# Gate logits of the routing step: the per-tile products and sums divided between the vector and scalar engines, with their semaphore counts and buffers

A Trainium2 kernel in raw Bass, reviewed for correctness before it was run.

## The reference

~~~python
import numpy as np
import jax
import jax.numpy as jnp
def _softmax(x, axis=-1):
    return jax.nn.softmax(x, axis=axis)
def _gelu(x):
    return jax.nn.gelu(x, approximate=True)
def _silu(x):
    return jax.nn.silu(x)
def _sigmoid(x):
    return jax.nn.sigmoid(x)
def _layernorm(x, axis=-1, eps=1e-05):
    m = jnp.mean(x, axis=axis, keepdims=True)
    v = jnp.var(x, axis=axis, keepdims=True)
    return (x - m) / jnp.sqrt(v + eps)
def _scatter_add(tgt, idx, src, axis=0):
    return tgt.at[idx].add(src)
def _segment_sum(src, seg, n):
    return jax.ops.segment_sum(src, seg, n)
kernel_name = 'mk_adj_ffn_d2_adj_r2_1c24be'
def setup_inputs(seed: int=0):
    np.random.seed(seed)
    _w = jnp.asarray
    def _rec_inputs():
        import jax
        import jax.numpy as jnp
        _gk = jax.random.key(seed)
        x = -0.0005207 + 1.001 * jax.random.normal(jax.random.fold_in(_gk, 1), (4096, 128), jnp.float32)
        _a = jax.random.bernoulli(jax.random.fold_in(_gk, 2), 0.000488281, (4096, 4096))
        _a = jnp.logical_or(_a, jnp.swapaxes(_a, -1, -2))
        _a = jnp.logical_or(_a, jnp.eye(4096, dtype=bool))
        _af = _a.astype(jnp.float32)
        _af = _af * jax.random.uniform(jax.random.fold_in(_gk, 3), (4096, 4096), jnp.float32, 0.05, 1)
        adj = _af
        return (x, adj)
    x, adj = _rec_inputs()
    def _L0_gnn_setup():
        import jax, jax.numpy as jnp
        import numpy as np
        THRESH = 1e-06
        EPS = 1e-08
        LN_EPS = 1e-05
        def _layer(h, M, W_in, b_in, W_out, b_out, W_self, b_self, gamma, beta):
            A = M / (jnp.sum(M, axis=0, keepdims=True) + EPS)
            mask = A > THRESH
            W = jnp.where(mask, A, 0.0)
            T = h @ W_in + b_in
            weighted_sum = jnp.einsum('ji,jd->id', W, T)
            weight_sum = jnp.sum(W, axis=0)
            has_edge = jnp.any(mask, axis=0)
            agg = jnp.where(has_edge[:, None], weighted_sum / (weight_sum[:, None] + EPS), T)
            agg = agg @ W_out + b_out
            out = agg + (h @ W_self + b_self)
            mu = jnp.mean(out, axis=-1, keepdims=True)
            var = jnp.mean(jnp.square(out - mu), axis=-1, keepdims=True)
            out = (out - mu) * jax.lax.rsqrt(var + LN_EPS) * gamma + beta
            return out
        key = jax.random.key(seed)
        ks = jax.random.split(key, 16)
        N, D_IN, D_H, D_OUT = (4096, 128, 256, 128)
        s = 0.05
        return {'node_features': jax.random.normal(ks[0], (N, D_IN), jnp.float32), 'mobility_matrix': jax.random.uniform(ks[1], (N, N), jnp.float32), 'W_in1': jax.random.normal(ks[2], (D_IN, D_H)) * s, 'b_in1': jnp.zeros((D_H,)), 'W_out1': jax.random.normal(ks[3], (D_H, D_H)) * s, 'b_out1': jnp.zeros((D_H,)), 'W_self1': jax.random.normal(ks[4], (D_IN, D_H)) * s, 'b_self1': jnp.zeros((D_H,)), 'g1': jnp.ones((D_H,)), 'be1': jnp.zeros((D_H,)), 'W_in2': jax.random.normal(ks[5], (D_H, D_OUT)) * s, 'b_in2': jnp.zeros((D_OUT,)), 'W_out2': jax.random.normal(ks[6], (D_OUT, D_OUT)) * s, 'b_out2': jnp.zeros((D_OUT,)), 'W_self2': jax.random.normal(ks[7], (D_H, D_OUT)) * s, 'b_self2': jnp.zeros((D_OUT,)), 'g2': jnp.ones((D_OUT,)), 'be2': jnp.zeros((D_OUT,))}
    _L0_gnn_all = _L0_gnn_setup()
    _L0_gnn_in = {k: v for k, v in _L0_gnn_all.items() if k in ('W_in1', 'b_in1', 'W_out1', 'b_out1', 'W_self1', 'b_self1', 'g1', 'be1', 'W_in2', 'b_in2', 'W_out2', 'b_out2', 'W_self2', 'b_self2', 'g2', 'be2')}
    del _L0_gnn_all
    def _L0_ffn_setup():
        import math
        import jax, jax.numpy as jnp
        import numpy as np
        CAPACITY_FACTOR = 1.25
        key = jax.random.key(seed)
        ks = jax.random.split(key, 5)
        B, L, D, F, E = (8, 4096, 128, 512, 8)
        h = jax.random.normal(ks[0], (B, L, D), dtype=jnp.float32)
        gate_w = jax.random.normal(ks[1], (D, E), dtype=jnp.float32) * 0.02
        gate_b = jnp.zeros((E,), dtype=jnp.float32)
        w1 = jax.random.normal(ks[2], (E, D, F), dtype=jnp.float32) * (1.0 / math.sqrt(D))
        b1 = jnp.zeros((E, F), dtype=jnp.float32)
        w2 = jax.random.normal(ks[3], (E, F, D), dtype=jnp.float32) * (1.0 / math.sqrt(F))
        b2 = jnp.zeros((E, D), dtype=jnp.float32)
        return {'h': h, 'gate_w': gate_w, 'gate_b': gate_b, 'w1': w1, 'b1': b1, 'w2': w2, 'b2': b2}
    _L0_ffn_all = _L0_ffn_setup()
    _L0_ffn_in = {k: v for k, v in _L0_ffn_all.items() if k in ('gate_w', 'gate_b', 'w1', 'b1', 'w2', 'b2')}
    del _L0_ffn_all
    def _L1_gnn_setup():
        import jax, jax.numpy as jnp
        import numpy as np
        N = 5000
        F = 128
        key = jax.random.key(seed)
        k1, k2 = jax.random.split(key)
        x = jax.random.normal(k1, (N, F), dtype=jnp.float32)
        A = jax.random.uniform(k2, (N, N), dtype=jnp.float32)
        W = jnp.ones((F,), dtype=jnp.float32)
        return {'input': x, 'A': A, 'W': W}
    _L1_gnn_all = _L1_gnn_setup()
    _L1_gnn_in = {k: v for k, v in _L1_gnn_all.items() if k in ('W',)}
    del _L1_gnn_all
    def _L1_ffn_setup():
        import jax, jax.numpy as jnp
        import numpy as np
        B, T, IN_DIM = (64, 128, 128)
        HID, OUT_DIM = (256, 128)
        N_LAYERS, N_EXPERTS, N_SHARED = (2, 16, 1)
        key = jax.random.key(seed)
        ks = jax.random.split(key, 10)
        s = 0.02
        x = jax.random.normal(ks[0], (B, T, IN_DIM), dtype=jnp.float32)
        route_id = jax.random.randint(ks[1], (B,), 0, N_EXPERTS)
        Wi = jax.random.normal(ks[2], (HID, IN_DIM), dtype=jnp.float32) * s
        bi = jnp.zeros((HID,), dtype=jnp.float32)
        Wr = jax.random.normal(ks[3], (N_LAYERS, N_EXPERTS, HID, HID), dtype=jnp.float32) * s
        br = jax.random.normal(ks[4], (N_LAYERS, N_EXPERTS, HID), dtype=jnp.float32) * s
        Ws = jax.random.normal(ks[5], (N_LAYERS, N_SHARED, HID, HID), dtype=jnp.float32) * s
        bs = jax.random.normal(ks[6], (N_LAYERS, N_SHARED, HID), dtype=jnp.float32) * s
        Wo = jax.random.normal(ks[7], (OUT_DIM, HID), dtype=jnp.float32) * s
        bo = jnp.zeros((OUT_DIM,), dtype=jnp.float32)
        return {'x': x, 'route_id': route_id, 'Wi': Wi, 'bi': bi, 'Wr': Wr, 'br': br, 'Ws': Ws, 'bs': bs, 'Wo': Wo, 'bo': bo}
    _L1_ffn_all = _L1_ffn_setup()
    _L1_ffn_in = {k: v for k, v in _L1_ffn_all.items() if k in ('route_id', 'Wi', 'bi', 'Wr', 'br', 'Ws', 'bs', 'Wo', 'bo')}
    del _L1_ffn_all
    return {'x': x, 'adj': adj, 'L0_gnn_W_in1': _L0_gnn_in['W_in1'], 'L0_gnn_b_in1': _L0_gnn_in['b_in1'], 'L0_gnn_W_out1': _L0_gnn_in['W_out1'], 'L0_gnn_b_out1': _L0_gnn_in['b_out1'], 'L0_gnn_W_self1': _L0_gnn_in['W_self1'], 'L0_gnn_b_self1': _L0_gnn_in['b_self1'], 'L0_gnn_g1': _L0_gnn_in['g1'], 'L0_gnn_be1': _L0_gnn_in['be1'], 'L0_gnn_W_in2': _L0_gnn_in['W_in2'], 'L0_gnn_b_in2': _L0_gnn_in['b_in2'], 'L0_gnn_W_out2': _L0_gnn_in['W_out2'], 'L0_gnn_b_out2': _L0_gnn_in['b_out2'], 'L0_gnn_W_self2': _L0_gnn_in['W_self2'], 'L0_gnn_b_self2': _L0_gnn_in['b_self2'], 'L0_gnn_g2': _L0_gnn_in['g2'], 'L0_gnn_be2': _L0_gnn_in['be2'], 'L0_ffn_gate_w': _L0_ffn_in['gate_w'], 'L0_ffn_gate_b': _L0_ffn_in['gate_b'], 'L0_ffn_w1': _L0_ffn_in['w1'], 'L0_ffn_b1': _L0_ffn_in['b1'], 'L0_ffn_w2': _L0_ffn_in['w2'], 'L0_ffn_b2': _L0_ffn_in['b2'], 'L1_gnn_W': _L1_gnn_in['W'], 'L1_ffn_route_id': _L1_ffn_in['route_id'], 'L1_ffn_Wi': _L1_ffn_in['Wi'], 'L1_ffn_bi': _L1_ffn_in['bi'], 'L1_ffn_Wr': _L1_ffn_in['Wr'], 'L1_ffn_br': _L1_ffn_in['br'], 'L1_ffn_Ws': _L1_ffn_in['Ws'], 'L1_ffn_bs': _L1_ffn_in['bs'], 'L1_ffn_Wo': _L1_ffn_in['Wo'], 'L1_ffn_bo': _L1_ffn_in['bo']}
def reference(x, adj, L0_gnn_W_in1, L0_gnn_b_in1, L0_gnn_W_out1, L0_gnn_b_out1, L0_gnn_W_self1, L0_gnn_b_self1, L0_gnn_g1, L0_gnn_be1, L0_gnn_W_in2, L0_gnn_b_in2, L0_gnn_W_out2, L0_gnn_b_out2, L0_gnn_W_self2, L0_gnn_b_self2, L0_gnn_g2, L0_gnn_be2, L0_ffn_gate_w, L0_ffn_gate_b, L0_ffn_w1, L0_ffn_b1, L0_ffn_w2, L0_ffn_b2, L1_gnn_W, L1_ffn_route_id, L1_ffn_Wi, L1_ffn_bi, L1_ffn_Wr, L1_ffn_br, L1_ffn_Ws, L1_ffn_bs, L1_ffn_Wo, L1_ffn_bo):
    import jax
    import jax.numpy as jnp
    def _L0_gnn_ref(node_features, mobility_matrix, W_in1, b_in1, W_out1, b_out1, W_self1, b_self1, g1, be1, W_in2, b_in2, W_out2, b_out2, W_self2, b_self2, g2, be2):
        import jax, jax.numpy as jnp
        import numpy as np
        THRESH = 1e-06
        EPS = 1e-08
        LN_EPS = 1e-05
        def _layer(h, M, W_in, b_in, W_out, b_out, W_self, b_self, gamma, beta):
            A = M / (jnp.sum(M, axis=0, keepdims=True) + EPS)
            mask = A > THRESH
            W = jnp.where(mask, A, 0.0)
            T = h @ W_in + b_in
            weighted_sum = jnp.einsum('ji,jd->id', W, T)
            weight_sum = jnp.sum(W, axis=0)
            has_edge = jnp.any(mask, axis=0)
            agg = jnp.where(has_edge[:, None], weighted_sum / (weight_sum[:, None] + EPS), T)
            agg = agg @ W_out + b_out
            out = agg + (h @ W_self + b_self)
            mu = jnp.mean(out, axis=-1, keepdims=True)
            var = jnp.mean(jnp.square(out - mu), axis=-1, keepdims=True)
            out = (out - mu) * jax.lax.rsqrt(var + LN_EPS) * gamma + beta
            return out
        h = _layer(node_features, mobility_matrix, W_in1, b_in1, W_out1, b_out1, W_self1, b_self1, g1, be1)
        h = jax.nn.relu(h)
        h = _layer(h, mobility_matrix, W_in2, b_in2, W_out2, b_out2, W_self2, b_self2, g2, be2)
        h = jax.nn.relu(h)
        return h
    def _L0_ffn_ref(h, gate_w, gate_b, w1, b1, w2, b2):
        import math
        import jax, jax.numpy as jnp
        import numpy as np
        CAPACITY_FACTOR = 1.25
        B, L, D = h.shape
        E = gate_w.shape[1]
        T = B * L
        C = max(1, math.ceil(CAPACITY_FACTOR * T / E))
        x = h.reshape(T, D)
        logits = x @ gate_w + gate_b
        probs = jax.nn.softmax(logits, axis=-1)
        idx = jnp.argmax(probs, axis=-1)
        prb = jnp.take_along_axis(probs, idx[:, None], axis=1)[:, 0]
        one_hot = jax.nn.one_hot(idx, E, dtype=jnp.float32)
        pos = (jnp.cumsum(one_hot, axis=0) * one_hot).sum(-1).astype(jnp.int32) - 1
        kept = pos < C
        pos_safe = jnp.where(kept, pos, C)
        buf = jnp.zeros((E, C, D), dtype=h.dtype).at[idx, pos_safe].set(x, mode='drop')
        hmid = jax.nn.relu(jnp.einsum('ecd,edf->ecf', buf, w1) + b1[:, None, :])
        ybuf = jnp.einsum('ecf,efd->ecd', hmid, w2) + b2[:, None, :]
        pos_g = jnp.minimum(pos, C - 1)
        y_tok = ybuf[idx, pos_g] * (prb * kept)[:, None]
        y = y_tok.reshape(B, L, D)
        y = jnp.nan_to_num(y, nan=0.0, posinf=10000.0, neginf=-10000.0)
        return y
    def _L1_gnn_ref(input, A, W):
        import jax, jax.numpy as jnp
        import numpy as np
        N = 5000
        F = 128
        hidden = input * W
        return A @ hidden
    def _L1_ffn_ref(x, route_id, Wi, bi, Wr, br, Ws, bs, Wo, bo):
        import jax, jax.numpy as jnp
        import numpy as np
        B, T, IN_DIM = (64, 128, 128)
        HID, OUT_DIM = (256, 128)
        N_LAYERS, N_EXPERTS, N_SHARED = (2, 16, 1)
        flat = x.reshape(-1, x.shape[-1])
        n_tok = flat.shape[0]
        route = jnp.repeat(route_id, n_tok // route_id.shape[0])
        h = jax.nn.relu(flat @ Wi.T + bi)
        n_layers, n_experts = (Wr.shape[0], Wr.shape[1])
        for l in range(n_layers):
            shared = (jnp.einsum('nd,shd->snh', h, Ws[l]) + bs[l][:, None, :]).mean(axis=0)
            routed = jnp.zeros_like(h)
            for e in range(n_experts):
                ye = h @ Wr[l, e].T + br[l, e]
                routed = routed + jnp.where((route == e)[:, None], ye, 0.0)
            h = jax.nn.relu(shared + routed + h)
        out = h @ Wo.T + bo
        return out.reshape(*x.shape[:-1], out.shape[-1])
    x = x + _L0_gnn_ref(_layernorm(x, axis=-1), adj, L0_gnn_W_in1, L0_gnn_b_in1, L0_gnn_W_out1, L0_gnn_b_out1, L0_gnn_W_self1, L0_gnn_b_self1, L0_gnn_g1, L0_gnn_be1, L0_gnn_W_in2, L0_gnn_b_in2, L0_gnn_W_out2, L0_gnn_b_out2, L0_gnn_W_self2, L0_gnn_b_self2, L0_gnn_g2, L0_gnn_be2)
    x = x + _L0_ffn_ref(_layernorm(x, axis=-1)[None], L0_ffn_gate_w, L0_ffn_gate_b, L0_ffn_w1, L0_ffn_b1, L0_ffn_w2, L0_ffn_b2)[0]
    x = x + _L1_gnn_ref(_layernorm(x, axis=-1), adj, L1_gnn_W)
    x = x + _L1_ffn_ref(_layernorm(x, axis=-1)[None], L1_ffn_route_id, L1_ffn_Wi, L1_ffn_bi, L1_ffn_Wr, L1_ffn_br, L1_ffn_Ws, L1_ffn_bs, L1_ffn_Wo, L1_ffn_bo)[0]
    return x
_drawn_inputs = setup_inputs
def setup_inputs(seed=0):
    import zlib
    import numpy as np
    out = dict(_drawn_inputs(seed))
    spreads = {'L0_gnn_b_in1': (0.0, 0.1),
     'L0_gnn_b_out1': (0.0, 0.1),
     'L0_gnn_b_self1': (0.0, 0.1),
     'L0_gnn_g1': (1.0, 0.2),
     'L0_gnn_be1': (0.0, 0.1),
     'L0_gnn_b_in2': (0.0, 0.1),
     'L0_gnn_b_out2': (0.0, 0.1),
     'L0_gnn_b_self2': (0.0, 0.1),
     'L0_gnn_g2': (1.0, 0.2),
     'L0_gnn_be2': (0.0, 0.1),
     'L0_ffn_gate_b': (0.0, 0.1),
     'L0_ffn_b1': (0.0, 0.8),
     'L0_ffn_b2': (0.0, 0.711),
     'L1_gnn_W': (1.0, 0.2),
     'L1_ffn_bi': (0.0, 0.8),
     'L1_ffn_bo': (0.0, 0.1)}
    factors = {'L1_ffn_Wi': 3.341,
     'L1_ffn_Wr': 7.205,
     'L1_ffn_br': 8.0,
     'L1_ffn_Ws': 7.185,
     'L1_ffn_bs': 8.0}
    for name, (base, spread) in spreads.items():
        noise = np.random.default_rng([zlib.crc32(name.encode()), seed]).standard_normal(out[name].shape)
        drawn = base * np.exp(spread * noise) if base else spread * noise
        out[name] = jnp.asarray(drawn.astype(out[name].dtype))
    for name, factor in factors.items():
        out[name] = (out[name] * factor).astype(out[name].dtype)
    return out
~~~

## The kernel before

This version passed the check below.

Parts that the change does not touch are left out, as marked.

~~~python
from contextlib import ExitStack
import concourse.bass as bass
from concourse import mybir
F32 = mybir.dt.float32
BF16 = mybir.dt.bfloat16
I8 = mybir.dt.int8
I32 = mybir.dt.int32
U32 = mybir.dt.uint32
ALU = mybir.AluOpType
ACT = mybir.ActivationFunctionType
AX = mybir.AxisListType
ds = bass.ds
P = 128
N = 4096
D = 128
DH = 256
NT = N // P
BT = 4
BW = BT * P
NB = N // BW
HT = NT // 2
HALF = HT * BW
QT = NT // 4
QUART = QT * BW
E1 = 8
F1 = 512
FK = F1 // P
CAP = -(-5 * N // (4 * E1))
CT = CAP // P
EPARTS = ((0, 3), (3, CT))
LPARTS = ((0, 2), (2, 4), (4, CT))
CHUNKS = ((0, 1), (1, 3), (3, 6), (6, 10), (10, 14), (14, 18), (18, 24), (24, 32))
FIRST = 1
XPARTS = tuple((t, t + BT) for t in range(0, NT, BT))
XC = len(XPARTS)
LAST = D - 1
WARM = 12
ROW = D + 2
E2 = 16
SEG = N // 64
SB = BW // SEG
KH = DH // P
L2 = 2
SH = SB // 2
NG = L2 * SB // SH
# ... lines 46 to 48 left out
THRESH = 1e-6
EPS = 1e-8
LN_EPS = 1e-5
GELU_SCALE = -4096.0
SUM_MAX = 4.0 / 4096.0 / THRESH
EMPTY_SCALE = -1024.0
INF = float("inf")
BIG = 1.0e4
NOWHERE = 1.0e6
CW = 2048
NC = HALF // CW
def build(nc, A, out):
    ctx = ExitStack()
    with ctx:
        def sb(name, shape, dt=F32):
            return ctx.enter_context(nc.sbuf_tensor(name, shape, dt))
        def pb(name, shape, dt=F32):
            return ctx.enter_context(nc.psum_tensor(name, shape, dt))
        def sem(name):
            return ctx.enter_context(nc.semaphore(name))
        thr_d = nc.dram_tensor("thr_d", [NB, BW], F32).ap()
        disp_d = nc.dram_tensor("disp_d", [E1 * CAP, ROW], F32).ap()
        y_d = nc.dram_tensor("y_d", [N, D], F32).ap()
        w_d = nc.dram_tensor("w_d", [L2 * E2, P, KH * DH], F32).ap()
        ring = [[sb(f"ring{s}{h}", [P, HALF]) for h in range(2)] for s in range(2)]
        S = sb("S", [P, NT * D])
        U = sb("U", [P, NT * D])
        R = sb("R", [P, NT * D])
# ... lines 77 to 80 left out
        W = sb("W", [P, 2 * DH + KH * 2 * D])
# ... lines 82 to 103 left out
        WORK = 24 * 256 + 88
# ... lines 105 to 107 left out
        pA, thr, aT = [part(BW * i, BW) for i in range(3)]
        hT = [part(BW * i, BW) for i in (3, 4)]
        own = part(5 * BW, BW)
        z1 = part(6 * BW, BT * DH)
        h1T = part(8 * BW, KH * BW)
        junk = part(10 * BW, CW // 4).bitcast(I8)
        turned_sums = part(11 * BW, BW)
        p2T, xb, o2, hnT, msk = [part(BW * i, BW) for i in range(5)]
        thr2 = [part(BW * (5 + i), BW) for i in range(2)]
        rows = part(7 * BW, BT * ROW)
        at = 7 * BW + BT * ROW
        g2, be2 = part(at, D), part(at + D, D)
        at += 2 * D
        lg, ex, sc, cw, w8, ends, gbc, shift = [part(at + 32 * i, 32) for i in range(8)]
        at += 256
        lmax, esum, slot_f, tok, over, limit = [part(at + 4 * i, 4) for i in range(6)]
        at += 24
        off, placed, gsum = [part(at + E1 * i, E1) for i in range(3)]
        at += 3 * E1
        idx = part(at, BT).bitcast(U32)
        at += 4
        oh = part(at, 16).bitcast(BF16)
        at += 16
        rb4 = part(at, 4)
        at += 4
        gate_rows = part(at, E1 * D)
        at += E1 * D
        gate_part = [part(at, BW), hnT, msk]
        assert at + BW <= WORK
        BY_ROWS = range(1, NB)
        HALVES = 2 * BT
        at = 0
        e_rows = [part(at + CT * ROW * i, CT * ROW) for i in range(2)]
        at += 2 * CT * ROW
        early = 7 * BW - (F1 + FK * D + D + FK)
        assert early >= at + F1 + FK * D and early >= 4 * BW
        e_w1 = [part(early, F1), part(at, F1)]
        e_w2 = [part(early + F1, FK * D), part(at + F1, FK * D)]
        at = 7 * BW
        e_b2 = [part(early + F1 + FK * D, D), part(at, D)]
        e_b1 = [part(early + F1 + FK * D + D, FK), part(at + D, FK)]
        at += D + FK
        e_idx = [part(at + 8 * i, CT).bitcast(U32) for i in range(2)]
        at += 16
        e_xT = U[:, 0:CAP]
        e_hm = U[:, CAP:(1 + FK) * CAP]
        e_y = [R[:, CAP * i:CAP * (i + 1)] for i in range(2)]
        e_lim, e_sub = [R[:, CAP * (2 + i):CAP * (3 + i)] for i in range(2)]
        e_odd = R[:, CAP * 4:CAP * 5].bitcast(I32)
        e_tags = [R[:, CAP * 5 + 2 * CT * i:CAP * 5 + 2 * CT * (i + 1)].rearrange("p (t c) -> p t c", t=CT, c=2) for i in range(2)]
        w_i = part(at, DH)
        at += DH
        w_o = part(at, KH * D)
        at += KH * D
        b_o = part(at, D)
        at += D
        b_i = part(at, KH)
        b_r = part(at + KH, L2 * KH * E2)
        at += KH + L2 * KH * E2
        b_s = part(at, L2 * KH)
        w_g = part(at + L2 * KH, 1)
# ... lines 169 to 181 left out
        SLICE = 4
        NS = L2 * E2 // SLICE
# ... lines 184 to 186 left out
        STORED = ((), (), (0,), (1,), (2, 3), (4,), (5, 6), (7,))
        HC = D // 2
        NQ = NT // 2
        QP = NQ // 4
        SW = BW // 2
# ... lines 192 to 210 left out
        SPLIT = range(1, NB)
# ... lines 212 to 216 left out
        HW = BW // 2
# ... lines 218 to 226 left out
        rstd3, nm3, ve3 = [e_rows[0][:, NT * i:NT * (i + 1)] for i in range(2, 5)]
        def tiles(ap, n=BT, w=D):
            return ap.rearrange("p (t d) -> p t d", t=n, d=w)
        sel = R[:, BW:BW + 1]
# ... lines 231 to 246 left out
        WEIGHTS = ((R[:, t_at:t_at + 1664 + KH], "first_weights"), (t_b1, "first_biases"), (b_us[:, D:2 * D], "b_out2_bc"),
                   (W_us[:, :, D:2 * D], "W_self2"), (gb1[:, :], "gb1"), (wgate[:, :], "gate_w"))
        zeros = U[:, 10 * ROW:10 * ROW + BW]
        FREE = -(-(10 * ROW + BW) // BW)
        NZ = N * D // (P * BW)
        FILLED = 16 * (NZ + 4)
# ... lines 253 to 255 left out
        PA = [pb(f"PA{i}", [P, BW]) for i in range(2)]
        SR = pb("SR", [P, BW])
        SM = pb("SM", [P, BW])
        T = [pb(f"T{i}", [P, BW]) for i in range(2)]
        O = [pb(f"O{i}", [P, BW]) for i in range(2)]
        HB = [PA[0], PA[1], SR, SM]
        LB = [SR, SM, O[0], O[1]]
        YB = [O[0], O[1], T[0]]
# ... lines 264 to 318 left out
        s_gate_rows = sem("s_gate_rows")
        s_gate_part = sem("s_gate_part")
        s_gate_sum = sem("s_gate_sum")
        s_gsum = sem("s_gsum")
        s_l2 = sem("s_l2")
# ... lines 324 to 339 left out
        s_wts3 = sem("s_wts3")
        s_yin = [sem(f"s_yin{c}") for c in range(len(CHUNKS))]
        s_mv3 = sem("s_mv3")
        s_rstd3 = sem("s_rstd3")
# ... lines 344 to 403 left out
        def store_half(eng, h):
            n = BT // 2
            at = (NB - 1) * BT + h * n
            eng.dma_start(out_t[:, at:at + n, :], tiles(ob[:, h * n * D:(h + 1) * n * D], n)).then_inc(s_last[h], 16)
        block = ctx.enter_context(nc.Block())
        @block.sync
        def _(sp):
# ... lines 411 to 450 left out
            def block_inputs(j, slot):
                sp.wait_ge(s_clean2, j - 1)
                alone(sp)
                sp.dma_start(thr2[slot][:, :], thr_d[ds(j, 1), :].to_broadcast([P, BW])).then_inc(s_thr2[slot], 16)
            def load_xb(j):
                sp.wait_ge(s_x1, j + 1)
                alone(sp)
                sp.dma_start(tiles(xb), x_t[:, ds(j * BT, BT), :]).then_inc(s_xb, 16)
            def tail_inputs():
                sp.wait_ge(s_u2u, 2 * NB)
# ... lines 461 to 463 left out
                sp.dma_start(gbc, A["gate_b_bc"]).then_inc(s_wts2, 16)
                sp.dma_start(gate_rows, A["gate_rows"]).then_inc(s_gate_rows, 16)
                sp.dma_start(w_s, A["WsT"]).then_inc(s_wself, 16)
            def refill2(j, slot):
                for n, q in enumerate(ORDER2):
                    if n < 3:
                        sp.wait_ge(s_quart2, (j - 2) * 3 + n + 1)
                    else:
                        sp.wait_ge(s_agg2, j - 1)
                    alone(sp)
                    load_quarter(sp, adjc, j, slot, q)
                    if n == 1:
                        if j == 2:
                            tail_inputs()
                        load_xb(j - 2)
                block_inputs(j, slot)
            for j in range(2, NB):
                refill2(j, 1 - j % 2)
            load_xb(NB - 2)
            for n, q in enumerate(ORDER2):
                if n < 3:
                    sp.wait_ge(s_quart2, (NB - 2) * 3 + n + 1)
                else:
                    sp.wait_ge(s_agg2, NB - 1)
                load_quarter(sp, adjT, 0, 1, q)
            load_xb(NB - 1)
            def load_weights(e, par):
                sp.dma_start(e_w1[par], A["w1"][ds(e, 1)].rearrange("o p f -> (o p) f")).then_inc(s_ein[par], 16)
                sp.dma_start(e_w2[par], A["w2"][ds(e, 1)].rearrange("o p f -> (o p) f")).then_inc(s_ein[par], 16)
                sp.dma_start(e_b1[par], A["b1"][ds(e, 1)].rearrange("o p f -> (o p) f")).then_inc(s_ein[par], 16)
                sp.dma_start(e_b2[par], A["b2_bc"][ds(e, 1)].rearrange("o p f -> (o p) f")).then_inc(s_ein[par], 16)
            sp.wait_ge(s_clean2, NB)
            alone(sp)
            for n, q in enumerate(ORDER2):
                if n == 2:
                    sp.wait_ge(s_gate_sum, (NB - 1) * HALVES)
                    alone(sp)
                    load_weights(0, 0)
                if n < 3:
                    sp.wait_ge(s_quart2, (NB - 1) * 3 + n + 1)
                else:
                    sp.wait_ge(s_agg2, NB)
                at = q % 2 * QUART
                sp.dma_start(ring[0][q // 2][:, at:at + QUART], A["Wr"][q // 2, :, at:at + QUART]).then_inc(s_ring[0][q], 16)
            sp.wait_ge(s_sc, 16 * NT)
            def load_rows(e, par):
                sp.dma_start(tiles(e_rows[par], CT, ROW), disp_t[:, ds(e * CT, CT), :]).then_inc(s_rin[par], 16)
            load_rows(0, 0)
            load_rows(1, 1)
            load_weights(1, 1)
            for dst, name in F2_INPUTS:
                sp.dma_start(dst, A[name]).then_inc(s_wts3, 16)
            for e in range(2, E1):
                sp.wait_ge(s_xTp, e - 1)
                sp.wait_ge(s_tags, e - 1)
                alone(sp)
                load_rows(e, e % 2)
                sp.wait_ge(s_ye, e)
                alone(sp)
                load_weights(e, e % 2)
                for i in STORED[e]:
                    sp.wait_ge(s_pre, i + 1)
                    alone(sp)
                    sp.dma_start(w_d[SLICE * i:SLICE * (i + 1)].rearrange("e p n -> p e n"), slice_of(i)).then_inc(s_wkept, 16)
            for par in range(2):
                sp.wait_ge(s_sc2[par], 16 * CT * E1 // 2)
            for c, (lo, hi) in enumerate(CHUNKS):
                sp.dma_start(tiles(R[:, lo * D:hi * D], hi - lo), y_t[:, lo:hi, :]).then_inc(s_yin[c], 16)
            def load_group(k, g):
                if k > 1:
# ... lines 534 to 539 left out
            def refill3(b, q):
# ... lines 541 to 547 left out
                load_quarter(sp, adjT, b, 1, q)
            sp.wait_ge(s_wts3, 16 * len(F2_INPUTS))
            sp.wait_ge(s_wkept, 16 * NS)
            refill3(1, 0)
# ... lines 552 to 576 left out
        def _(act):
            def check(k, q):
                slot = slot_of(k)
                if q == 0 and k >= 2:
                    act.wait_ge(s_bad, k - 1)
                    alone(act)
# ... lines 583 to 601 left out
                last.then_inc(s_z, 1)
            def relu_h1(k):
                if k == 0:
                    act.wait_ge(s_wts, 16 * len(WEIGHTS))
                act.wait_ge(s_zT, k + 1)
                for f in range(KH):
                    last = nc.scalar.activation(h1T[:, f * BW:(f + 1) * BW], T[f][:, :], ACT.Relu,
                                                bias=gb1[:, KH + f:KH + f + 1], scale=gb1[:, f:f + 1])
                last.then_inc(s_h1T, 1)
            act.wait_ge(s_const, 1)
            for q in range(4):
                check(0, q)
            evac_hT(0)
            for k in range(1, NB):
                evac_hT(k)
                check(k, 0)
                check(k, 1)
                normalise(k - 1)
                relu_h1(k - 1)
                check(k, 2)
                check(k, 3)
            normalise(NB - 1)
            relu_h1(NB - 1)
            def step2(k, slot, rnd, prev, nxt):
                if not prev:
                    return
                act.wait_ge(s_agg2, k)
                act.wait_ge(s_t2, k)
                nc.scalar.copy(p2T, PA[1 - slot][:, :]).then_inc(s_p2, 1)
                if k in BY_ROWS:
                    for n in range(HALVES):
                        act.wait_ge(s_gate_part, (k - 1) * HALVES + n + 1)
                        alone(act)
                        part_of = gate_part[n % len(gate_part)]
                        for i in range(E1 // 2):
                            some = part_of[:, i * D:(i + 1) * D]
                            at = n * (E1 // 2) + i
                            last = nc.scalar.activation(some, some, ACT.Copy, accum_out=lg[:, at:at + 1])
                        last.then_inc(s_gate_sum, 1)
                else:
                    act.wait_ge(s_hn2p, 1)
                    nc.scalar.copy(hnT, T[1][:, :]).then_inc(s_hn2T, 1)
                if k == NB:
                    act.wait_ge(s_shift, 1)
                    for t in range(BT):
                        at = (NB - 1) * BW + t * D
                        last = nc.scalar.activation(rows[:, t * ROW:t * ROW + D], S[:, at:at + D], ACT.Identity,
                                                    bias=placed[:, BT + t:BT + t + 1], scale=rstd[:, t:t + 1])
                    last.then_inc(s_rows, 1)
                act.wait_ge(s_l2, k)
                nc.scalar.activation(ex, lg, ACT.Exp).then_inc(s_ex, 1)
            peeled(act, step2, lambda k: step2(k, 0, 0, True, False))
            def expert(e, par):
                act.wait_ge(s_xTp, e + 1)
                nc.scalar.copy(e_xT[:, 0:BW], T[0][:, :])
                nc.scalar.copy(e_xT[:, BW:CAP], T[1][:, 0:CAP - BW]).then_inc(s_xT, 1)
                act.wait_ge(s_ein[par], (e // 2 + 1) * 64)
                if e == E1 - 1:
                    for n, (lo, hi) in enumerate(LPARTS):
                        for f in range(FK):
                            q = n * FK + f
                            act.wait_ge(s_h1, e * (2 * FK) + q + 1)
                            nc.scalar.activation(e_hm[:, f * CAP + lo * P:f * CAP + hi * P], HB[q % 4][:, 0:(hi - lo) * P],
                                                 ACT.Relu, bias=e_b1[par][:, f:f + 1]).then_inc(s_hm, 1)
                    return
                for q in range(2 * FK):
                    f, c = q // 2, q % 2
# ... lines 669 to 671 left out
            for e in range(E1):
                expert(e, e % 2)
            act.wait_ge(s_wts3, 16 * len(F2_INPUTS))
            act.wait_ge(s_fin2, 1)
            for c, (lo, hi) in enumerate(CHUNKS):
# ... lines 677 to 765 left out
        def _(pool):
# ... lines 767 to 776 left out
            def inv_sqrt(n, var, s_in, at_in, s_out, nth, ve=ve, rstd=rstd):
# ... lines 778 to 781 left out
                alone(pool)
                nc.gpsimd.tensor_tensor(rstd[:, 0:n], ve[:, 0:n], neg_half[:, 0:1].to_broadcast([P, n]), ALU.pow).then_inc(s_out, 1)
            mv8 = tiles(mv[:, :], 8, 2)
            nc.gpsimd.memset(at_last, 0.0)
            for c, (lo, hi) in enumerate(XPARTS):
                inv_sqrt(hi - lo, tiles(mv0, NT, 2)[:, lo:hi, 1], s_mv0, c + 1, s_rstd0, c + 1, ve0[:, lo:hi], rstd0[:, lo:hi])
            nc.gpsimd.memset(at_last[:, LAST:D], 1.0)
            nc.gpsimd.affine_select(out=sel, in_=sel, compare_op=ALU.not_equal, fill=1.0, base=-LAST,
# ... lines 790 to 798 left out
            pool.drain()
            nc.gpsimd.memset(tiles(fill, 10, ROW)[:, :, D + 1], NOWHERE).then_inc(s_zero, 1)
            def moments(k):
                pool.wait_ge(s_mv, k + 1)
# ... lines 803 to 805 left out
                alone(pool)
                nc.gpsimd.tensor_tensor(rstd[:, 0:BT], ve[:, 0:BT], neg_half[:, 0:1].to_broadcast([P, BT]), ALU.pow)
                pool.drain()
                nc.gpsimd.tensor_tensor(nm, nm, rstd[:, 0:BT], ALU.mult).then_inc(s_rstd, 1)
            def own_T2(k):
                pool.wait_ge(s_u2u, 2 * k + 2)
                alone(pool)
                at = cols_of(k)
                nc.gpsimd.tensor_tensor(tiles(own), tiles(U[:, at]), ne[:, blk(k) * BT:(blk(k) + 1) * BT].unsqueeze(2).to_broadcast([P, BT, D]), ALU.mult)
                pool.drain()
                nc.gpsimd.tensor_tensor(R[:, at], R[:, at], own, ALU.add).then_inc(s_own, 1)
# ... lines 817 to 826 left out
            def step2(k, slot, rnd, prev, nxt):
                if not prev:
                    return
                for nth in (2 * k - 1, 2 * k):
                    pool.wait_ge(s_mv2, nth)
                    alone(pool)
                    nc.gpsimd.tensor_tensor(rstd[:, 0:BT], ve[:, 0:BT], neg_half[:, 0:1].to_broadcast([P, BT]), ALU.pow).then_inc(s_rstd2, 1)
                pool.wait_ge(s_idx, k)
                if k == NB:
# ... lines 836 to 851 left out
            for c, (lo, hi) in enumerate(CHUNKS):
                pool.wait_ge(s_mv3, c + 1)
                alone(pool)
                power = nc.gpsimd.tensor_tensor(rstd3[:, lo:hi], ve3[:, lo:hi], neg_half[:, 0:1].to_broadcast([P, hi - lo]), ALU.pow)
                if c < FIRST:
                    power.then_inc(s_rstd3, 1)
# ... lines 858 to 862 left out
            def store_rows(k):
                pool.wait_ge(s_out, k + 1)
                alone(pool)
                nc.gpsimd.dma_start(out_t[:, ds((k - 1) * BT, BT), :], tiles(ob)).then_inc(s_stored, 16)
            def add_bias(k, normed):
                pool.wait_ge(s_hn3, normed)
                alone(pool)
                nc.gpsimd.tensor_tensor(tiles(x3_of(k)), tiles(x3_of(k)), b_o.unsqueeze(1).to_broadcast([P, BT, D]), ALU.add).then_inc(s_x3b, 1)
            first_power = 8 + XC
            for k in range(1, NB):
# ... lines 873 to 876 left out
            for h in range(2):
                some = slice(h * H2, (h + 1) * H2)
                inv_sqrt(H2, mv8[:, some, 1], s_mv4, NB + h, s_rstd4, first_power + NB + h, ve[:, some], rstd[:, some])
            store_rows(NB - 1)
            add_bias(NB, NB + 1)
        @block.vector
        def _(dve):
            mv8 = tiles(mv[:, :], 8, 2)
            def stats(tile_of, n, first=0):
                for t in range(first, n):
# ... lines 887 to 904 left out
            def moments_x(c):
# ... lines 906 to 913 left out
                last.then_inc(s_mv0, 1)
                nc.vector.memset(tiles(S[:, lo * D:hi * D], hi - lo)[:, :, LAST:D], 1.0)
            for c in range(XC):
                moments_x(c)
# ... lines 918 to 928 left out
            def verdict(k):
# ... lines 930 to 932 left out
                alone(dve)
                nc.vector.tensor_reduce(cdiff, csum[slot_of(k)], AX.X, ALU.add)
                dve.drain()
                nc.vector.tensor_reduce(smax, sumc, AX.X, ALU.max)
                nc.vector.tensor_scalar(bad1, cdiff, 0.0, None, ALU.not_equal)
                dve.drain()
                nc.vector.scalar_tensor_tensor(bad, smax, SUM_MAX, bad1, ALU.is_ge, ALU.add).then_inc(s_bad, 1)
                nc.vector.tensor_tensor(tiles(empties), identb.unsqueeze(1).to_broadcast([P, BT, P]), nn.unsqueeze(2).to_broadcast([P, BT, P]),
                                        ALU.mult).then_inc(s_diag, 1)
            def row_of_sums(src):
                nc.vector.transpose(fix_turn, src)
                dve.drain()
                nc.vector.tensor_reduce(pA[:, 0:16], fix_turn.rearrange("p (b j) -> p b j", b=16, j=32), AX.X, ALU.add)
                dve.drain()
                for r in range(1, 4):
                    nc.vector.tensor_copy(pA[0:32, 16 * r:16 * r + 16], pA[32 * r:32 * r + 32, 0:16])
                dve.drain()
                nc.vector.tensor_reduce(tot, pA[0:32, 0:64].rearrange("p (r b) -> p b r", r=4, b=16), AX.X, ALU.add)
                dve.drain()
                nc.vector.tensor_copy(fix_turn[0:32, :].rearrange("p (b j) -> p b j", b=16, j=32), tot.unsqueeze(2).to_broadcast([32, 16, 32]))
                dve.drain()
                nc.vector.transpose(fix_acc[0:32, :], fix_turn[0:32, :])
# ... lines 955 to 1011 left out
            def self_rows(k):
                for u in range(2):
                    dve.wait_ge(s_self, k * 2 + u + 1)
                    alone(dve)
                    some = slice(u * 2 * DH, (u + 1) * 2 * DH)
                    nc.vector.tensor_copy(z1[:, some], O[u][:, :]).then_inc(s_zpre, 1)
                dve.drain()
            def out_tiles(k):
# ... lines 1020 to 1031 left out
            def layer2_inputs(k):
                dve.drain()
                for u in range(2):
# ... lines 1035 to 1037 left out
                    cols = slice(blk(k) * BW + u * 2 * D, blk(k) * BW + (u + 1) * 2 * D)
                    if blk(k) == FREE - 1 and u == 0:
                        dve.wait_ge(s_fill, FILLED)
                        alone(dve)
                    nc.vector.tensor_tensor(tiles(U[:, cols], 2), src[:, :, 0:D], b_us[:, 0:D].unsqueeze(1).to_broadcast([P, 2, D]), ALU.add)
                    nc.vector.tensor_tensor(tiles(R[:, cols], 2), src[:, :, D:2 * D], b_us[:, D:2 * D].unsqueeze(1).to_broadcast([P, 2, D]),
                                            ALU.add).then_inc(s_u2u, 1)
            def aggregate(k):
# ... lines 1046 to 1063 left out
            def fold_weights():
                dve.wait_ge(s_wts, 16 * len(WEIGHTS))
                alone(dve)
                for kk in range(KH):
                    nc.vector.tensor_scalar(t_in1d[:, kk * P:(kk + 1) * P], t_in1T[:, kk * P:(kk + 1) * P],
                                            t_in1T[:, kk * P + LAST:kk * P + LAST + 1], None, ALU.subtract)
                dve.drain()
                nc.vector.tensor_copy(tiles(t_in1d, KH, P)[:, :, LAST], t_bin1).then_inc(s_wprep, 1)
                nc.vector.tensor_tensor(b_us[:, D:2 * D], b_us[:, D:2 * D], t_bs2, ALU.add)
                dve.wait_ge(s_wprod, 1)
                nc.vector.tensor_copy(W_s1, SR[:, 0:DH])
                nc.vector.tensor_copy(W_io, O[0][:, 0:DH])
                nc.vector.tensor_copy(W_us[:, :, 0:D], tiles(O[1][:, 0:2 * D], KH))
                nc.vector.tensor_copy(b_us[:, 0:D], O[1][:, 2 * D:3 * D]).then_inc(s_wready, 1)
                dve.drain()
# ... lines 1079 to 1113 left out
            def e3(ap):
                return tiles(ap, BT, E1)
            def bce(ap):
                return ap.unsqueeze(2).to_broadcast([P, BT, E1])
            def bct(ap):
                return ap.unsqueeze(1).to_broadcast([P, BT, E1])
            rows3 = tiles(rows, BT, ROW)
            def normed_rows(x1, tiles_of):
                for t in tiles_of:
                    nc.vector.tensor_scalar(rows[:, t * ROW:t * ROW + D], x1[t], mv8[:, t, 0:1], rstd[:, t:t + 1], ALU.subtract, ALU.mult)
            def add_branch(k):
                j = k - 1
                nc.vector.tensor_copy(rb4, rb[:, ds(j * BT, BT)])
                dve.wait_ge(s_t2, k + 1)
                alone(dve)
                dve.drain()
                for t in range(BT):
                    c = slice(t * D, (t + 1) * D)
                    last = nc.vector.scalar_tensor_tensor(o2[:, c], T[0][:, c], rb4[:, t:t + 1], R[:, ds(j * BW + t * D, D)], ALU.mult, ALU.add)
                last.then_inc(s_t2u, 1)
                dve.drain()
                ot = [o2[:, t * D:(t + 1) * D] for t in range(BT)]
                lnorm_stats(lambda t: ot[t])
                for t in range(BT):
                    nc.vector.scalar_tensor_tensor(ot[t], ot[t], mv8[:, t, 0:1], g2, ALU.subtract, ALU.mult)
                dve.drain()
                lnorm_scale(k, 0)
                for t in range(BT):
                    nc.vector.scalar_tensor_tensor(ot[t], ot[t], rstd[:, t:t + 1], be2, ALU.mult, ALU.add)
                dve.drain()
                dve.wait_ge(s_xb, k * 16)
                alone(dve)
                x1 = S[:, ds(j * BW, BW)]
                nc.vector.scalar_tensor_tensor(x1, o2, 0.0, xb, ALU.max, ALU.add).then_inc(s_x1, 1)
                dve.drain()
            def gate_products(k, x1, halves):
                half = E1 // 2
                if k == 1 and halves[0] == 0:
                    dve.wait_ge(s_gate_rows, 16)
                    alone(dve)
                for n in halves:
                    t, h = n // 2, n % 2
                    if n >= len(gate_part):
                        dve.wait_ge(s_gate_sum, (k - 1) * HALVES + n + 1 - len(gate_part))
                        alone(dve)
                    nc.vector.tensor_tensor(tiles(gate_part[n % len(gate_part)], half), x1[t].unsqueeze(1).to_broadcast([P, half, D]),
                                            tiles(gate_rows[:, h * half * D:(h + 1) * half * D], half), ALU.mult).then_inc(s_gate_part, 1)
            def route(k):
                j = k - 1
                if k > 1:
                    dve.wait_ge(s_sc, (k - 1) * (16 * BT))
                    alone(dve)
                x1 = [S[:, ds(j * BW + t * D, D)] for t in range(BT)]
                if k in BY_ROWS:
                    gate_products(k, x1, range(0, 3))
                lnorm_stats(lambda t: x1[t])
                if k in BY_ROWS:
                    gate_products(k, x1, range(3, 4))
                nc.vector.tensor_tensor(e3(shift), bct(gsum), bce(mv8[:, 0:BT, 0]), ALU.mult)
                nc.vector.tensor_copy(rows3[:, :, D + 1], tok)
                if k == NB:
                    nc.vector.tensor_scalar(placed[:, 0:BT], mv8[:, 0:BT, 0], -1.0, None, ALU.mult)
                dve.drain()
                lnorm_scale(k, 1)
                nc.vector.tensor_tensor(e3(shift), e3(shift), bce(rstd[:, 0:BT]), ALU.mult)
                if k == NB:
                    nc.vector.tensor_tensor(placed[:, BT:2 * BT], placed[:, 0:BT], rstd[:, 0:BT], ALU.mult).then_inc(s_shift, 1)
                else:
                    gate_products(k, x1, range(4, 5))
                    normed_rows(x1, range(BT))
                    gate_products(k, x1, range(5, HALVES))
                dve.drain()
                nc.vector.tensor_tensor(shift, gbc, shift, ALU.subtract)
                if k in BY_ROWS:
                    dve.wait_ge(s_gate_sum, k * HALVES)
                    alone(dve)
                    nc.vector.tensor_tensor(e3(lg), e3(lg), bce(rstd[:, 0:BT]), ALU.mult)
                else:
                    dve.wait_ge(s_lg, 1)
                    alone(dve)
                    nc.vector.tensor_tensor(e3(lg), e3(SR[:, 0:BT * E1]), bce(rstd[:, 0:BT]), ALU.mult)
                if k < NB:
                    nc.vector.tensor_scalar(tok, tok, float(BW), None, ALU.add)
                dve.drain()
                nc.vector.tensor_tensor(lg, lg, shift, ALU.add)
                dve.drain()
                nc.vector.tensor_reduce(lmax, e3(lg), AX.X, ALU.max)
                dve.drain()
                nc.vector.tensor_tensor(e3(sc), e3(lg), bce(lmax), ALU.is_equal)
                dve.drain()
                nc.vector.tensor_tensor(sc, sc, w8, ALU.mult)
                nc.vector.tensor_tensor(e3(lg), e3(lg), bce(lmax), ALU.subtract).then_inc(s_l2, 1)
                dve.drain()
                nc.vector.tensor_reduce(over, e3(sc), AX.X, ALU.max)
                dve.drain()
                nc.vector.tensor_tensor(e3(oh), e3(sc), bce(over), ALU.is_equal).then_inc(s_oh, 1)
                dve.drain()
                nc.vector.tensor_tensor(cw, ends, oh, ALU.mult)
                dve.wait_ge(s_ex, k)
                alone(dve)
                nc.vector.tensor_reduce(esum, e3(ex), AX.X, ALU.add)
                dve.drain()
                nc.vector.tensor_reduce(limit, e3(cw), AX.X, ALU.add)
                nc.vector.reciprocal(rows3[:, :, D], esum)
                dve.drain()
# ... lines 1219 to 1227 left out
                dve.drain()
                nc.vector.tensor_reduce(slot_f, e3(cw), AX.X, ALU.add)
                dve.drain()
                nc.vector.tensor_tensor(over, slot_f, limit, ALU.is_gt)
                dve.drain()
                nc.vector.scalar_tensor_tensor(idx, over, NOWHERE, slot_f, ALU.mult, ALU.add).then_inc(s_idx, 1)
                if k < NB:
                    nc.vector.tensor_reduce(placed, SM[:, BT * E1:2 * BT * E1].rearrange("p (t e) -> p e t", t=BT, e=E1), AX.X, ALU.add)
                    dve.drain()
                    nc.vector.tensor_tensor(off, off, placed, ALU.add)
# ... lines 1238 to 1267 left out
            def tags(e, par):
                dve.wait_ge(s_rin[par], (e // 2 + 1) * 16)
                alone(dve)
                nc.vector.tensor_copy(e_tags[par], tiles(e_rows[par], CT, ROW)[:, :, D:D + 2]).then_inc(s_tags, 1)
                dve.drain()
            def expert(e, par, rnd):
                def read(n):
                    lo, hi = parts_of(e)[n]
                    dve.wait_ge(s_yp, e * 2 + n + 1)
                    alone(dve)
                    return nc.vector.tensor_tensor(tiles(e_y[par][:, lo * D:hi * D], hi - lo), tiles(YB[n][:, 0:(hi - lo) * D], hi - lo),
                                                   e_b2[par].unsqueeze(1).to_broadcast([P, hi - lo, D]), ALU.add)
                def scale(n):
                    for q in range(*parts_of(e)[n]):
# ... lines 1282 to 1317 left out
                else:
                    for n in range(len(LPARTS)):
                        read(n)
                        dve.drain()
                        scale(n)
                        finite(n)
            def add_self(i):
                l = i // (NS // L2)
                if i % 2 == 0:
                    dve.wait_ge(s_ring[0][i // 2], 16 * 8)
                    alone(dve)
                shared = w_s[:, l * KH * DH:(l + 1) * KH * DH].unsqueeze(1).to_broadcast([P, SLICE, KH * DH])
                nc.vector.tensor_tensor(slice_of(i), slice_of(i), shared, ALU.add).then_inc(s_pre, 1)
            for e in range(2):
# ... lines 1332 to 1334 left out
            for e in range(E1):
# ... lines 1336 to 1338 left out
                if e + 4 < NS:
                    add_self(e + 4)
            dve.wait_ge(s_wts3, 16 * len(F2_INPUTS))
            for l in range(L2):
                for kk in range(KH):
# ... lines 1344 to 1350 left out
            def moments_y(c):
# ... lines 1352 to 1359 left out
                dve.drain()
                last = nc.vector.tensor_scalar(ve3[:, lo:hi], tiles(mv3, NT, 2)[:, lo:hi, 1], LN_EPS, None, ALU.add)
                if c >= FIRST:
                    last = nc.vector.tensor_scalar(nm3[:, lo:hi], tiles(mv3, NT, 2)[:, lo:hi, 0], -1.0, None, ALU.mult)
                last.then_inc(s_mv3, 1)
                dve.drain()
            moments_y(0)
            for c in range(1, len(CHUNKS)):
                moments_y(c)
                if c == FIRST:
# ... lines 1370 to 1383 left out
            def relu_rows(k, g):
# ... lines 1385 to 1387 left out
                for m in range(KH):
                    src = (T, PA)[g % 2][m][:, 0:SH * SEG]
                    bias = b_last[:, l * KH + m, s:s + SH].unsqueeze(2).to_broadcast([P, SH, SEG])
                    add = nc.vector.tensor_tensor(tiles(group_rows(g, m), SH, SEG), tiles(src, SH, SEG), bias, ALU.add)
                    if m == 0:
                        add.then_inc(s_la, 1)
# ... lines 1394 to 1420 left out
            def row_forms():
                dve.wait_ge(s_wkept, 16 * NS)
                alone(dve)
                dve.wait_ge(s_hid2, len(CHUNKS) - FIRST)
                alone(dve)
                nc.vector.tensor_tensor(T1, B12, B11, ALU.subtract)
# ... lines 1427 to 1467 left out
            def add_outer(b):
# ... lines 1469 to 1477 left out
                else:
                    dve.drain()
                    for half, some in ((Eh, slice(0, SW)), (Fh, slice(SW, BW))):
                        nc.vector.scalar_tensor_tensor(oT[:, some], PA[1][:, some], w_g[:, 0:1], half, ALU.mult, ALU.add).then_inc(s_oT, 1)
            def aggregate_rows(k):
                x3 = x3_of(k)
# ... lines 1484 to 1570 left out
        def _(pe):
# ... lines 1572 to 1588 left out
            def products(X, slot, lo, hi, s_quarter, order=range(NT), bank=None):
                out_T = PA[slot if bank is None else bank]
                for n in range(lo, hi):
                    t = order[n]
                    mm = nc.tensor.matmul(out_T[:, :], X[:, t * D:(t + 1) * D], ring[slot][t // HT][:, (t % HT) * BW:(t % HT + 1) * BW],
                                          start=n == 0, stop=n == NT - 1)
                    if n % QT == QT - 1 and n < NT - 1:
                        mm.then_inc(s_quarter, 1)
                return mm
# ... lines 1598 to 1656 left out
            FIRST_PIECES = ((29, turn_h, 0), (30, lambda k: weight_products(), 0))
# ... lines 1658 to 2003 left out
def kernel(**inputs):
# ... lines 2005 to 2017 left out
    L = {
# ... lines 2019 to 2034 left out
        "gate_b_bc": _np.tile(bc(g["L0_ffn_gate_b"]), (1, BT)),
# ... lines 2036 to 2052 left out
    for name, a in L.items():
        a = _np.ascontiguousarray(a)
        arrays[f"in_{name}"] = a
        A[name] = nc.dram_tensor(f"in_{name}", a.shape, _mybir.dt.from_np(a.dtype), kind="ExternalInput").ap()
    out = nc.dram_tensor("out_x", (N, D), F32, kind="ExternalOutput").ap()
# ... lines 2058 to 2061 left out
~~~

## The change

The gate logits of blocks 1 to NB-1 were formed by vector products in eight half tiles per block, and the scalar engine summed every half through `accum_out`. The change divides the summing: for each token tile the scalar engine still sums the first four experts, while the vector engine multiplies and reduces the last four itself through `gate_part[2]`. The first-half products alternate between `gate_part[0]` and `gate_part[1]`. The hand-over counts fall from eight to four per block, which halves the scalar engine's share of the work.

~~~diff
--- before.py
+++ after.py
@@ -134,9 +134,8 @@
         at += E1 * D
         gate_part = [part(at, BW), hnT, msk]
         assert at + BW <= WORK
         BY_ROWS = range(1, NB)
-        HALVES = 2 * BT
         at = 0
         e_rows = [part(at + CT * ROW * i, CT * ROW) for i in range(2)]
         at += 2 * CT * ROW
         early = 7 * BW - (F1 + FK * D + D + FK)
@@ -495,9 +494,9 @@
             sp.wait_ge(s_clean2, NB)
             alone(sp)
             for n, q in enumerate(ORDER2):
                 if n == 2:
-                    sp.wait_ge(s_gate_sum, (NB - 1) * HALVES)
+                    sp.wait_ge(s_gate_sum, (NB - 1) * BT)
                     alone(sp)
                     load_weights(0, 0)
                 if n < 3:
                     sp.wait_ge(s_quart2, (NB - 1) * 3 + n + 1)
@@ -628,15 +627,14 @@
                 act.wait_ge(s_agg2, k)
                 act.wait_ge(s_t2, k)
                 nc.scalar.copy(p2T, PA[1 - slot][:, :]).then_inc(s_p2, 1)
                 if k in BY_ROWS:
-                    for n in range(HALVES):
-                        act.wait_ge(s_gate_part, (k - 1) * HALVES + n + 1)
+                    for t in range(BT):
+                        act.wait_ge(s_gate_part, (k - 1) * BT + t + 1)
                         alone(act)
-                        part_of = gate_part[n % len(gate_part)]
                         for i in range(E1 // 2):
-                            some = part_of[:, i * D:(i + 1) * D]
-                            at = n * (E1 // 2) + i
+                            some = gate_part[t % 2][:, i * D:(i + 1) * D]
+                            at = t * E1 + i
                             last = nc.scalar.activation(some, some, ACT.Copy, accum_out=lg[:, at:at + 1])
                         last.then_inc(s_gate_sum, 1)
                 else:
                     act.wait_ge(s_hn2p, 1)
@@ -1145,31 +1143,33 @@
                 alone(dve)
                 x1 = S[:, ds(j * BW, BW)]
                 nc.vector.scalar_tensor_tensor(x1, o2, 0.0, xb, ALU.max, ALU.add).then_inc(s_x1, 1)
                 dve.drain()
-            def gate_products(k, x1, halves):
+            def gate_products(k, x1, t):
                 half = E1 // 2
-                if k == 1 and halves[0] == 0:
+                x1_t = x1[t].unsqueeze(1).to_broadcast([P, half, D])
+                if k == 1 and t == 0:
                     dve.wait_ge(s_gate_rows, 16)
                     alone(dve)
-                for n in halves:
-                    t, h = n // 2, n % 2
-                    if n >= len(gate_part):
-                        dve.wait_ge(s_gate_sum, (k - 1) * HALVES + n + 1 - len(gate_part))
-                        alone(dve)
-                    nc.vector.tensor_tensor(tiles(gate_part[n % len(gate_part)], half), x1[t].unsqueeze(1).to_broadcast([P, half, D]),
-                                            tiles(gate_rows[:, h * half * D:(h + 1) * half * D], half), ALU.mult).then_inc(s_gate_part, 1)
+                if t >= 2:
+                    dve.wait_ge(s_gate_sum, (k - 1) * BT + t - 1)
+                    alone(dve)
+                nc.vector.tensor_tensor(tiles(gate_part[t % 2], half), x1_t, tiles(gate_rows[:, 0:half * D], half), ALU.mult).then_inc(s_gate_part, 1)
+                nc.vector.tensor_tensor(tiles(gate_part[2], half), x1_t, tiles(gate_rows[:, half * D:E1 * D], half), ALU.mult)
+                dve.drain()
+                nc.vector.tensor_reduce(lg[:, t * E1 + half:(t + 1) * E1], tiles(gate_part[2], half), AX.X, ALU.add)
+                dve.drain()
             def route(k):
                 j = k - 1
                 if k > 1:
                     dve.wait_ge(s_sc, (k - 1) * (16 * BT))
                     alone(dve)
                 x1 = [S[:, ds(j * BW + t * D, D)] for t in range(BT)]
                 if k in BY_ROWS:
-                    gate_products(k, x1, range(0, 3))
+                    gate_products(k, x1, 0)
                 lnorm_stats(lambda t: x1[t])
                 if k in BY_ROWS:
-                    gate_products(k, x1, range(3, 4))
+                    gate_products(k, x1, 1)
                 nc.vector.tensor_tensor(e3(shift), bct(gsum), bce(mv8[:, 0:BT, 0]), ALU.mult)
                 nc.vector.tensor_copy(rows3[:, :, D + 1], tok)
                 if k == NB:
                     nc.vector.tensor_scalar(placed[:, 0:BT], mv8[:, 0:BT, 0], -1.0, None, ALU.mult)
@@ -1178,15 +1178,15 @@
                 nc.vector.tensor_tensor(e3(shift), e3(shift), bce(rstd[:, 0:BT]), ALU.mult)
                 if k == NB:
                     nc.vector.tensor_tensor(placed[:, BT:2 * BT], placed[:, 0:BT], rstd[:, 0:BT], ALU.mult).then_inc(s_shift, 1)
                 else:
-                    gate_products(k, x1, range(4, 5))
+                    gate_products(k, x1, 2)
                     normed_rows(x1, range(BT))
-                    gate_products(k, x1, range(5, HALVES))
+                    gate_products(k, x1, 3)
                 dve.drain()
                 nc.vector.tensor_tensor(shift, gbc, shift, ALU.subtract)
                 if k in BY_ROWS:
-                    dve.wait_ge(s_gate_sum, k * HALVES)
+                    dve.wait_ge(s_gate_sum, k * BT)
                     alone(dve)
                     nc.vector.tensor_tensor(e3(lg), e3(lg), bce(rstd[:, 0:BT]), ALU.mult)
                 else:
                     dve.wait_ge(s_lg, 1)
~~~

## The check

The check is the build for the chip, then a run in the instruction-level simulator with its race detector on. The run must end, and the outputs must be finite and agree with the reference within bounds. The ways it can end:

A. it passes
B. a data race: two accesses to the same memory (SBUF, PSUM or DRAM) that nothing orders, a PSUM bank conflict among them
C. a semaphore race: a wait that different increments can meet, or an increment or clear that is not ordered with a wait and can change what the wait sees
D. deadlock or hang: instructions wait on each other for ever, whether the build finds the cycle, the simulator stops, or the run times out
E. NaN or inf turns up in an output or on the way
F. wrong values: finite, but they differ from the reference by more than the check allows
G. a read of memory that was never written or still holds another tile's data, or an access out of bounds
H. the build refuses the kernel: no space, an operand or instruction that the hardware rules do not allow, or a check of the builder such as low-precision accumulation
I. the chip stops the program with an error

## The review, before the run

**Semaphore counts.** `s_gate_part` now rises once per tile, four per block. The scalar engine waits for `(k - 1) * BT + t + 1`, which matches. `s_gate_sum` also rises four per block, and `route` waits for `k * BT`. Over k = 1..7 the total is 28, which equals the sync engine's `(NB - 1) * BT`. These counts are consistent, and both semaphores only rise.

**`gate_part[0]` and `gate_part[1]`.** Tile 2 overwrites buffer 0 after `s_gate_sum >= (k-1)*4 + 1`, so tile 0 has been summed. Tile 3 overwrites buffer 1 after `+2`, so tile 1 has been summed. The next block starts after `dve.wait_ge(s_gate_sum, k * BT)`. Safe.

**Deadlock.** Tiles 0 and 1 need no answer from the scalar engine. Tiles 2 and 3 wait only for sums whose products are already issued. Safe.

**`lg`.** The scalar engine writes columns t*8+0..3 and the vector engine writes t*8+4..7, so the columns are disjoint and all 32 are written. The previous block's `Exp` read of `lg` is ordered by `dve.wait_ge(s_ex, k)` in the earlier `route`. The vector engine's own product, reduce and later use have `dve.drain()` between them. Safe.

**Shapes and numerics.** `tiles(gate_part[2], half)` is [P, 4, 128], and reducing along X gives four columns. Expert order is unchanged and the sums stay in fp32. Safe.

**`gate_part[2]`, which is `msk`.** This place deserves the least trust. `msk` is `part(4 * BW, BW)`, columns 2048 to 2560 of the work buffer. The early expert weights begin at `early = 7 * BW - (F1 + FK * D + D + FK)` = 3584 - 1156 = 2428. So `e_w1[0]` covers 2428 to 2940 and shares columns 2428 to 2560 with `msk`.

The sync engine loads it with `load_weights(0, 0)` after `sp.wait_ge(s_gate_sum, (NB - 1) * BT)`. The other gate buffers do not meet that load: `hnT` ends at 2048 and `gate_part[0]` lies near column 5712. The wait therefore guards `msk`.

Before the change the scalar engine read `msk`, so its last sum implied that every product in `msk` had been written and read. Now the vector engine alone writes and reads `msk`. The signal comes from the first product of the tile:
- `...gate_part[t % 2]...then_inc(s_gate_part, 1)` lets the scalar engine sum and raise `s_gate_sum`.
- The write to `gate_part[2]` and the `tensor_reduce` that reads it come later in the vector queue.

At k = 7, t = 3, `s_gate_sum` can reach 28 while that second product and its reduce are still outstanding. Nothing in this chain orders them before the DMA into `e_w1[0]`.

**Other waits that could close it.**
- `load_xb(NB - 1)` waits for `s_x1`, which `add_branch` raises before `route`.
- `s_clean2 >= NB` reports the cleaning of block 7. The pipeline should do this before or beside routing block 6. Had it come after `route(7)`, the old `s_gate_sum` wait would have been redundant.
- `s_quart2 >= (NB-1)*3 + 2` is the middle of the last aggregation. It helps only if the tensor engine waits for `s_oh` of k = 7 before that point. That schedule is not shown, but the same redundancy argument makes it unlikely.

In time the gap is small. Four short activations take about as long as one 512-wide product plus one reduce, and the DMA adds about 2 µs. Wrong values are therefore unlikely, but a detector that follows ordering would report the overlap.

**`msk` towards later cleaning.** Both uses appear to be on the vector queue, and the closing `dve.drain()` covers them.

Chances: A 17%, B 75%, C 2%, D 1%, E 1%, F 2%, G 1%, H 1%, I 0%.

Forecast: B

## The result

The version failed with a data race.

~~~text
RaceCondition: Single-core race (core 0)
WRITE(work) without proper synchronization with prior op READ(work) which is DVE instruction #958, but this WRITE is only synchronized with DVE instructions through #956. The current op is SDMA packets on HWDGE queue of SP (qSPDynamicHW) engines 0,1,2,3,4,5,6,7,8,9,10,11,12,13,14,15 (#119 on engine 0).
Prior Instruction I-10033 : DVE TensorReduce out=[dt.float32@work_set+4388:[[6232, 128], [1, 4]]] in=[dt.float32@work_set+2048:[[6232, 128], [128, 4], [1, 128]]] op=AluOpType.add axis=AxisListType.X 
Current Instruction I-277 :  SP DMACopy out=[dt.float32@work_set+2428:[[6232, 128], [1, 512]]] in=[dt.float32@in_w1_set:[[512, 128], [1, 512]]] queue=qSPDynamicHW mode=Copy oob_is_err=True cce_op=AluOpType.bypass single_packet=False ant_dge_precooked=True  update:S[s_ein0]+=16
~~~

## The repair

A later version passed the same check. Against the failing version:

~~~diff
--- before.py
+++ after.py
@@ -489,19 +489,19 @@
             def load_weights(e, par):
                 sp.dma_start(e_w1[par], A["w1"][ds(e, 1)].rearrange("o p f -> (o p) f")).then_inc(s_ein[par], 16)
                 sp.dma_start(e_w2[par], A["w2"][ds(e, 1)].rearrange("o p f -> (o p) f")).then_inc(s_ein[par], 16)
                 sp.dma_start(e_b1[par], A["b1"][ds(e, 1)].rearrange("o p f -> (o p) f")).then_inc(s_ein[par], 16)
                 sp.dma_start(e_b2[par], A["b2_bc"][ds(e, 1)].rearrange("o p f -> (o p) f")).then_inc(s_ein[par], 16)
             sp.wait_ge(s_clean2, NB)
             alone(sp)
             for n, q in enumerate(ORDER2):
                 if n == 2:
-                    sp.wait_ge(s_gate_sum, (NB - 1) * BT)
+                    sp.wait_ge(s_l2, NB - 1)
                     alone(sp)
                     load_weights(0, 0)
                 if n < 3:
                     sp.wait_ge(s_quart2, (NB - 1) * 3 + n + 1)
                 else:
                     sp.wait_ge(s_agg2, NB)
                 at = q % 2 * QUART
                 sp.dma_start(ring[0][q // 2][:, at:at + QUART], A["Wr"][q // 2, :, at:at + QUART]).then_inc(s_ring[0][q], 16)
             sp.wait_ge(s_sc, 16 * NT)
~~~

## Why

**The fault.** The sync engine's early weight load shares columns with a gate buffer. `msk` is `part(4 * BW, BW)`, columns 2048 to 2560. `early` is 3584 - 1156 = 2428, so `e_w1[0]` covers 2428 to 2940. The two share 132 columns.

`load_weights(0, 0)` is issued after `sp.wait_ge(s_gate_sum, (NB - 1) * BT)`, that is 28. The scalar engine raises `s_gate_sum` after it has summed one first-half product.

In the version before, the scalar engine read every gate product placed in `msk`. Its last count therefore covered all of them.

After the change, `gate_part[2]`, which is `msk`, is written and read by the vector engine alone. Its order within a tile is:

- the first-half product, with `.then_inc(s_gate_part, 1)`;
- the second-half product into `gate_part[2]`;
- `dve.drain()`;
- `nc.vector.tensor_reduce(lg[:, t * E1 + half:(t + 1) * E1], tiles(gate_part[2], half), AX.X, ALU.add)`.

For k = 7 and t = 3 the scalar engine waits for `(k - 1) * BT + t + 1` = 28. The first product of that tile supplies this count. The scalar engine can then raise `s_gate_sum` to 28, and the sync engine may start its load. Neither step waits for the second product or the reduce.

**The message.** The reduce writes `work_set+4388`. `lg` starts at 7 * 512 + 4 * 130 + 256 = 4360, so 4388 is `lg` column 28, which is t * 8 + 4 with t = 3. The input at 2048 is `msk`. The current instruction writes 2428 with length 512, which is `e_w1[0]`.

The address gives the tile and the counts give the block. The reduces of earlier blocks stand in the vector queue before the product that supplies count 28, so the one left uncovered is that of k = 7.

"Only synchronized with DVE instructions through #956", against a reduce numbered #958, fits a first product at #956 and a second at #957, if drains are not numbered. The message does not say what #956 is.

By the same order the second product's write to `msk` is uncovered as well. The tool named only the read.

**The repair.** One line changes: the guard becomes `sp.wait_ge(s_l2, NB - 1)`. In the code printed, `s_l2` rises once per `route`, at the subtraction of `lmax` from `lg`. Its seventh increment belongs to k = 7.

That instruction stands after all of `gate_products` in the same vector queue, with drains between, and it uses the `lg` that the reduce filled. It also follows `dve.wait_ge(s_gate_sum, k * BT)`, so the scalar engine's sums stay covered.

This is a cure. The load is now ordered after the last gate product and reduce in `msk`, whichever engine runs faster. The two new halves of `gate_products` and the counts of four per block are untouched, and the later version passed with them, so this check finds no fault there.

**Not settled.** The run stopped at the race, so it does not show whether the bytes were ever wrong. It also does not show how much later the weight load starts under the new wait.

## On a chip

The checker objects to a missing order that the chip does not supply either: the Trainium skill's page "Trainium Architecture — The Big Picture" calls unsynchronised concurrent access to one memory a real hazard. If the load landed early, the sums of experts 6 and 7 for that tile could take in weight data, or the late product could overwrite part of expert 0's `w1`. The vector engine has only two short operations left while the scalar sums and the load's latency still lie ahead, so harm would need unlucky timing; this rests on the code and the skill's timings, and no chip run is shown.

## The review in hindsight

The review named the cause and the letter. The deciding step was to work out the columns, "2428 to 2940 and shares columns 2428 to 2560 with `msk`", and then to ask who now reads `msk`. "Now the vector engine alone writes and reads `msk`" is the change that the old wait no longer covered. The tool message shows those columns, and its `lg` address confirms t = 3.

The weaker step was the dismissal of `s_quart2` by "the same redundancy argument makes it unlikely". That infers from the existence of the old wait that no other wait covers the load, and it is not an ordering read from code. The result bore it out, and the schedule that would settle it is in lines left out.

## What to carry to other kernels

When work on a buffer moves from one engine to another, find every wait that guards a later reuse of that buffer and check that its semaphore still rises after the new last access. A count raised by a second engine covers the first engine's queue, unless another wait adds to it, only up to the instruction that released the second engine. Work out the address ranges of aliased buffers: here the wait was in the sync engine's weight load, far from the edited arithmetic, and its count had been updated correctly while its meaning had changed.
